# A change to a kernel

A Trainium2 kernel in raw Bass. Each change is traced through the code before it is run; then its result is given, and at the end why.

## The inputs

The reference program's inputs, by name, type and shape:

~~~text
L0_attn_x: float32 [1, 4096, 256]
L0_attn_W_in: float32 [256, 800]
L0_attn_conv_k: float32 [4, 1, 288]
L0_attn_theta: float32 [1, 1, 32, 8, 8]
L0_attn_decay_slopes: float32 [28]
L0_attn_anchor_slopes: float32 [4]
L0_attn_score_scale: float32 [32]
L0_attn_W_re: float32 [8, 8]
L0_attn_W_im: float32 [8, 8]
L0_attn_norm_scale: float32 [16]
L0_attn_W_out: float32 [256, 256]
L0_ffn_w_router: float32 [8, 256]
L0_ffn_w1_stack: float32 [8, 256, 256]
L0_ffn_w2_stack: float32 [8, 256, 256]
L0_ffn_ws1: float32 [512, 256]
L0_ffn_ws2: float32 [256, 512]
~~~

## The kernel

This version passes the check below. Parts that the changes do not touch are left out, as marked.

~~~python
import math
from contextlib import ExitStack
import numpy as np
import concourse.bass as bass
from concourse import mybir
F32 = mybir.dt.float32
F32R = mybir.dt.float32r
I32 = mybir.dt.int32
U32 = mybir.dt.uint32
ALU = mybir.AluOpType
ACT = mybir.ActivationFunctionType
AX = mybir.AxisListType
P = 128
TOKENS, D = 4096, 256
TILES = TOKENS // P
CB = D // P
# ... lines 17 to 21 left out
GROUPS = TILES // GT
GN = GT * P
K, H, M, KQ, TAPS = 32, 8, 8, 4, 4
NDECAY = 28
KH = K * H
CH = K * H * M
HM = H * M
REP = K // KQ
QW = KQ * HM
MEM = KH + K
# ... lines 32 to 39 stand in the diff
MAGIC = 12582912.0
LOG2E = 1.0 / math.log(2.0)
LN2_HI = 0.693359375
LN2_LO = math.log(2.0) - LN2_HI
# ... lines 44 to 53 stand in the diff
    def leave(self, passes):
        assert self.n - self.start == self.per, (self.n - self.start, self.per)
# ... lines 56 to 65 stand in the diff
def build(nc, a):
    with ExitStack() as top:
        def sem(name):
            return top.enter_context(nc.semaphore(name))
        def sb(stack, name, shape, dt=F32):
            return stack.enter_context(nc.sbuf_tensor(name, shape, dt))
        k = {}
        k["x"] = sb(top, "x_all", [P, TILES * D])
        for part in ("hi", "lo"):
            k["w1" + part] = sb(top, "w1" + part, [P, CB * FALL], F32R)
            k["wr" + part] = sb(top, "wr" + part, [P, CB * E], F32R)
            k["wo" + part] = sb(top, "wo" + part, [P, CB * D], F32R)
            k["wc" + part] = sb(top, "wc" + part, [P, CB * TAPS * MEM], F32R)
            k["wq" + part] = sb(top, "wq" + part, [P, CB * 2 * QW], F32R)
        k["theta"] = sb(top, "theta_turns", [P, CH])
# ... lines 81 to 83 left out
        k["ones"] = sb(top, "ones", [P, P])
        k["ones2"] = sb(top, "ones2", [2, P], F32R)
        k["slope"] = sb(top, "neg_slope", [P, K])
        k["sscale"] = sb(top, "score_scale", [P, K])
        k["pos"] = sb(top, "pos_all", [P, TILES])
        k["dist"] = sb(top, "dist_all", [P, TILES])
        k["iota8"] = sb(top, "iota8", [P, E])
        k["st"] = sb(top, "bn_all", [P, TILES * 6])
        k["mean"] = sb(top, "mean_all", [P, TILES])
        k["rstd"] = sb(top, "rstd_all", [P, TILES])
# ... lines 94 to 100 stand in the diff
    def sem(name):
        taken.append(nc.alloc_semaphore(name=name))
        return taken[-1]
    part(sem)
    nc.clear_and_free_semaphores(taken)
    nc.all_engine_barrier()
def rsqrt_rows(ch, v, k, tmp):
    st = k["st"][:, :].rearrange("p (n s) -> p n s", s=6)
    var, t, y = tmp[:, 0:TILES], tmp[:, TILES:2 * TILES], k["rstd"][:, :]
    ch.link(v.tensor_tensor(t, st[:, :, 1], st[:, :, 4], ALU.subtract))
    ch.link(v.tensor_tensor(t, t, t, ALU.mult))
    ch.link(v.tensor_tensor(var, st[:, :, 2], st[:, :, 5], ALU.add))
    ch.link(v.tensor_scalar(var, var, 1.0 / D, EPS, ALU.mult, ALU.add))
    ch.link(v.scalar_tensor_tensor(var, t, 0.25, var, ALU.mult, ALU.add))
# ... lines 115 to 123 left out
def setup(nc, a, k, sem, sb):
    SW = 2560
    with ExitStack() as c:
# ... lines 127 to 131 left out
        zeros, zeroed, slots_zeroed = sb(c, "zeros", [P, 8 * D]), sem("zeroed"), sem("slots_zeroed")
        ipos = sb(c, "ipos", [P, TILES], I32)
        tmp = sb(c, "root_tmp", [P, 2 * TILES])
        weights_in = [sem(f"weights_in{i}") for i in range(3)]
        smalls_in, x_in = sem("smalls_in"), [sem(f"x_in{g}") for g in range(GROUPS)]
        hi_done, lo_done = sem("w_hi_done"), sem("w_lo_done")
        folded, sp_exp, consts, g_chain = sem("folded"), sem("sp_exp"), sem("consts"), sem("setup_pool_chain")
        v_chain, sp_in = sem("setup_dve_chain"), sem("softplus_in")
# ... lines 140 to 147 left out
        with nc.Block() as block:
            @block.sync
            def _(sp):
# ... lines 151 to 153 left out
                sp.wait_ge(zeroed, 1)
                zv = a["slots_x"].rearrange("(n p) d -> p n d", p=P)
                for i in range(SLOT_TILES // 8):
                    sp.dma_start(zv[:, 8 * i:8 * (i + 1), :], zeros[:, :].rearrange("p (n d) -> p n d", d=D)).then_inc(slots_zeroed, 16)
                for i, (n, src, _) in enumerate(loads):
                    if i >= 3:
                        sp.wait_ge(lo_done, i - 2)
                    sp.dma_start(stage[i % 3][:, 0:n].rearrange("p (c f) -> p c f", c=src.shape[1]),
                                 src).then_inc(weights_in[i % 3], 16)
                sp.wait_ge(lo_done, NL)
                winv = a["w_mem"].rearrange("(c p) f -> p c f", p=P)
                sp.dma_start(stage[0][:, 0:CB * MEM].rearrange("p (c f) -> p c f", c=CB), winv).then_inc(smalls_in, 16)
# ... lines 166 to 168 left out
                sp.wait_ge(slots_zeroed, 16 * (SLOT_TILES // 8))
            @block.gpsimd
            def _(g):
# ... lines 172 to 180 left out
                g.memset(k["ones2"][:, :].bitcast(F32), 1.0).then_inc(consts, 1)
                g.iota(ipos[:, :], pattern=[[P, TILES]], base=0, channel_multiplier=1).then_inc(consts, 1)
            @block.scalar
            def _(act):
                bc = lambda ap: ap.partition_broadcast(P)
                act.dma_start(convb[:, :], bc(a["conv_k"])).then_inc(smalls_in, 16)
                act.dma_start(k["theta"][:, :], bc(a["theta"])).then_inc(smalls_in, 16)
# ... lines 188 to 190 left out
                act.dma_start(small[:, 4 * H:4 * H + K], bc(a["slopes"])).then_inc(smalls_in, 16)
                act.dma_start(k["sscale"][:, :], bc(a["score_scale"])).then_inc(smalls_in, 16)
                for i, (n, _, (hi, lo)) in enumerate(loads):
                    act.wait_ge(weights_in[i % 3], 16 * (i // 3 + 1))
                    act.activation(hi, stage[i % 3][:, 0:n], ACT.Copy).then_inc(hi_done, 1)
# ... lines 196 to 198 left out
                for j in range(TAPS):
                    act.wait_ge(folded, j + 1)
                    act.activation(k["wchi"][:, :].rearrange("p (c j f) -> p c j f", c=CB, j=TAPS)[:, :, j, :],
                                   qstage[:, 0:CB * MEM].rearrange("p (c f) -> p c f", c=CB),
                                   ACT.Copy).then_inc(hi_done, 1)
                act.wait_ge(folded, TAPS + 1)
                act.activation(k["wqhi"][:, :], qstage[:, :], ACT.Copy).then_inc(hi_done, 1)
            @block.vector
            def _(v):
# ... lines 208 to 217 left out
                for i, (n, _, (hi, lo)) in enumerate(loads):
                    v.wait_ge(weights_in[i % 3], 16 * (i // 3 + 1))
                    v.wait_ge(hi_done, i + 1)
                    v.tensor_tensor(lo, stage[i % 3][:, 0:n], hi.bitcast(F32), ALU.subtract).then_inc(lo_done, 1)
                v.wait_ge(consts, 2)
                ch.link(v.tensor_copy(k["pos"][:, :], ipos[:, :]))
                ch.link(v.tensor_scalar(k["dist"][:, :], k["pos"][:, :], -1.0, float(TOKENS - 1), ALU.mult, ALU.add))
                v.wait_ge(smalls_in, 16 * 10)
                ch.link(v.tensor_scalar(k["theta"][:, :], k["theta"][:, :], 1.0 / (2.0 * math.pi), None, ALU.mult))
# ... lines 227 to 243 left out
                ch.link(v.tensor_scalar(k["slope"][:, :], q, -1.0, None, ALU.mult))
                wm = stage[0][:, 0:CB * MEM].rearrange("p (c f) -> p c f", c=CB)
                for j in range(TAPS):
# ... lines 247 to 253 left out
                    v.tensor_tensor(k["wclo"][:, :].rearrange("p (c j f) -> p c j f", c=CB, j=TAPS)[:, :, j, :],
                                    qstage[:, 0:CB * MEM].rearrange("p (c f) -> p c f", c=CB),
                                    k["wchi"][:, :].bitcast(F32).rearrange("p (c j f) -> p c j f", c=CB, j=TAPS)[:, :, j, :],
                                    ALU.subtract).then_inc(lo_done, 1)
                v.wait_ge(lo_done, NL + TAPS)
# ... lines 259 to 264 left out
                for cb in range(CB):
# ... lines 266 to 275 left out
                    last = v.tensor_tensor(q2, q2, t, ALU.add)
                    if cb < CB - 1:
                        ch.link(last)
                last.then_inc(folded, 1)
                v.wait_ge(folded, TAPS + 1)
                v.wait_ge(hi_done, NL + TAPS + 1)
                v.tensor_tensor(k["wqlo"][:, :], qstage[:, :], k["wqhi"][:, :].bitcast(F32),
                                ALU.subtract).then_inc(lo_done, 1)
def ffn(nc, a, k, sem, sb, ph, store):
    with ExitStack() as c:
# ... lines 286 to 289 left out
        route(nc, a, k, t, sem, sb, ph + "r_")
        shared(nc, a, k, t, sem, sb, ph + "s_", 0, scatter=True)
        experts(nc, a, k, t, sem, sb, ph + "e_")
        shared(nc, a, k, t, sem, sb, ph + "c_", GROUPS // 2, scatter=False)
        finish(nc, a, k, sem, sb, ph + "z_", store)
# ... lines 295 to 297 left out
def route(nc, a, k, t, sem, sb, ph):
    with ExitStack() as c:
        s = lambda n: sem(ph + n)
# ... lines 301 to 308 left out
        ge, den = (sb(c, ph + n, [P, TILES]) for n in ("ge", "den"))
        W = TILES * E
        oh = [sb(c, f"{ph}oh{j}", [P, W]) for j in range(TOP)]
        both, run, pos, one = (sb(c, ph + n, [P, W]) for n in ("both", "run", "pos", "one"))
# ... lines 313 to 317 left out
        psT = [c.enter_context(nc.psum_tensor(f"{ph}psT{i}", [P, GN], F32)) for i in range(CB)]
# ... lines 319 to 323 left out
        FU = FE // P
        with nc.Block() as block:
            @block.tensor
            def _(pe):
# ... lines 328 to 348 left out
                pe.matmul(psC[:, 0:W], k["ones"][:, :], both[:, :], start=True, stop=True).then_inc(ranks_ready, 1)
            @block.scalar
            def _(act):
                with act.Fori(0, GROUPS) as it:
                    for cb in range(CB):
                        act.wait_ge(xT_ready, it * CB + (cb + 1))
                        act.activation(xh[:, cb * GN:(cb + 1) * GN], psT[cb][:, :], ACT.Copy).then_inc(xh_ready, 1)
                act.wait_ge(gap_ready, 1)
                act.activation(ge[:, :], den[:, :], ACT.Exp).then_inc(exp_ready, 1)
# ... lines 358 to 439 left out
            def _(g):
                g.iota(tile_no[:, :], pattern=[[1, SLOT_TILES]], base=0, channel_multiplier=0).then_inc(iota_ready, 1)
                for u in range(UNITS):
                    cols = slice(u * FU * D, (u + 1) * FU * D)
# ... lines 444 to 456 left out
def shared(nc, a, k, t, sem, sb, ph, g0, scatter):
    HALF = GROUPS // 2
    ST = TILES // HALF
    FSB, F0 = FS // P, E * FE // P
    with ExitStack() as c:
# ... lines 462 to 466 left out
        rows = [sb(c, f"{ph}rows{i}", [P, D if scatter else TOP * D]) for i in range(ST)]
        slot_now = sb(c, ph + "slot_now", [P, ST * TOP], U32)
        idle = sb(c, ph + "idle", [1, ST + 4])
        psT = [c.enter_context(nc.psum_tensor(f"{ph}psT{i}", [P, GN], F32)) for i in range(CB)]
# ... lines 471 to 478 left out
        with nc.Block() as block:
# ... lines 480 to 527 left out
            def _(v):
                X = k["x"]
# ... lines 530 to 537 left out
                def fill(it, i):
                    normalise(v, k, it * ST + i, rows[i][:, :]).then_inc(rows_ready, 1)
# ... lines 540 to 544 left out
                def group(it, last):
                    for cb in range(CB):
                        v.wait_ge(xh_ready, it * CB + (cb + 1))
                        v.tensor_tensor(xl[:, cb * GN:(cb + 1) * GN], psT[cb][:, :],
                                        xh[:, cb * GN:(cb + 1) * GN].bitcast(F32), ALU.subtract).then_inc(xl_ready, 1)
                    for f in range(FSB + 1):
# ... lines 551 to 557 left out
                        if f:
                            v.wait_ge(hh_ready, it * FSB + f)
                            v.tensor_tensor(hl[f - 1][:, :], h[(f - 1) % 2][:, :], hh[f - 1][:, :].bitcast(F32),
                                            ALU.subtract).then_inc(hl_ready, 1)
# ... lines 562 to 564 left out
                    for q in range(2):
                        v.wait_ge(out_ready, 2 * it + (q + 1))
                        xs = X[:, bass.ds((g0 + it) * GT * D + q * 2 * D, 2 * D)]
                        v.scalar_tensor_tensor(xs, psO[q][:, :], 0.5, xs, ALU.mult, ALU.add).then_inc(out_added, 1)
# ... lines 569 to 576 left out
                    else:
                        for i in range(ST):
# ... lines 579 to 581 left out
                            for j in range(TOP):
                                v.scalar_tensor_tensor(xs, rows[i][:, j * D:(j + 1) * D], t["gate"][:, bass.ds(n + j * TILES, 1)],
                                                       xs, ALU.mult, ALU.add).then_inc(rows_ready, 1)
                                v.wait_ge(rows_ready, it * (ST * TOP) + (TOP * i + j + 1))
                            v.bn_stats(k["st"][:, bass.ds(n * 6, 6)], xs).then_inc(stats_done, 1)
# ... lines 587 to 593 left out
            def _(g):
# ... lines 595 to 599 left out
                with g.Fori(0, HALF) as it:
# ... lines 601 to 614 left out
                    g.tensor_tensor(idle[:, ST + 3:ST + 4], idle[:, 0:1], idle[:, 1:2], ALU.add).then_inc(slots_taken, 1)
def experts(nc, a, k, t, sem, sb, ph):
    PAIRS = SLOT_TILES // 2
    PW = 2 * D
    with ExitStack() as c:
        s = lambda n: sem(ph + n)
# ... lines 621 to 637 left out
        def ahead(n, by):
            return not isinstance(n, int) or 0 <= n + by < PAIRS
        def quarter(block, tile):
            return slice(block * D + tile * P, block * D + (tile + 1) * P)
        with nc.Block() as block:
# ... lines 643 to 695 left out
            def _(act):
                def step(n, par):
                    if ahead(n, 2):
                        act.wait_ge(xT_ready, n + 3)
                        need(act, up_ready, n + 1)
                        act.activation(xh[par][:, :], psX[:, :], ACT.Copy).then_inc(xh_ready, 1)
# ... lines 702 to 705 left out
                    if ahead(n, 0):
                        act.wait_ge(hT_ready, n + 1)
                        need(act, down_ready, n - 1)
                        act.activation(hh[par][:, :], psH[:, :], ACT.Copy).then_inc(hh_ready, 1)
                steps(act, step)
            @block.vector
            def _(v):
                def step(n, par):
                    if ahead(n, 2):
                        v.wait_ge(xh_ready, n + 3)
                        need(v, up_ready, n + 1)
                        v.tensor_tensor(xl[par][:, :], psX[:, :], xh[par][:, :].bitcast(F32), ALU.subtract).then_inc(xl_ready, 1)
# ... lines 718 to 722 left out
                    if ahead(n, 0):
                        v.wait_ge(hh_ready, n + 1)
                        need(v, down_ready, n - 1)
                        v.tensor_tensor(hl[par][:, :], psH[:, :], hh[par][:, :].bitcast(F32), ALU.subtract).then_inc(hl_ready, 1)
# ... lines 727 to 733 left out
            def _(sp):
                xv = a["slots_x"].rearrange("(n i p) d -> n p i d", p=P, i=2)
                yv = a["slots_y"].rearrange("(n i p) d -> n p i d", p=P, i=2)
                def load(n, par):
                    sp.dma_start(xs[par][:, :].rearrange("p (i d) -> p i d", i=2),
                                 xv[bass.ds(n, 1)].rearrange("o p i d -> (o p) i d")).then_inc(xs_in[par], 16)
                load(0, 0)
                load(1, 1)
                def step(n, par):
                    if ahead(n, 4):
                        sp.wait_ge(xT_ready, n + 3)
                        load(n + 4, par)
                    if ahead(n, -1):
                        sp.wait_ge(out_ready, n)
# ... lines 748 to 756 left out
                for par in range(2):
                    sp.wait_ge(stored[par], 16 * (PAIRS // 2))
def finish(nc, a, k, sem, sb, ph, store):
    with ExitStack() as c:
        s = lambda n: sem(ph + n)
        tmp = sb(c, ph + "root_tmp", [P, 2 * TILES])
        chain, stored = s("dve_chain"), s("stored")
        with nc.Block() as block:
            if store:
                @block.sync
                def _(sp):
# ... lines 768 to 771 left out
                    sp.wait_ge(stored, 16 * GROUPS)
# ... lines 773 to 777 left out
def attention(nc, a, k, sem, sb):
    X = k["x"]
    TWO_PI = 2.0 * math.pi
    XC = P + TAPS
    with ExitStack() as c:
        s = lambda n: sem("at_" + n)
        xn = sb(c, "at_xn", [P, D])
        xh, xl = ([sb(c, f"at_{n}{i}", [P, CB * XC], F32R) for i in range(2)] for n in ("xh", "xl"))
        turns = sb(c, "at_turns", [P, CH])
        feat = [sb(c, f"at_feat{i}", [P, 2 * CH]) for i in range(2)]
# ... lines 788 to 796 stand in the diff
        pow2 = sb(c, "at_pow2", [P, K], I32)
        y2 = sb(c, "at_y2", [P, 2 * KH])
        y = sb(c, "at_y", [P, KH])
        ys = y
        yh, yl = (sb(c, "at_" + n, [P, KH], F32R) for n in ("yh", "yl"))
        rden = sb(c, "at_rden", [P, 2 * K])
        tmp = sb(c, "at_rt", [P, 2 * TILES])
        ps = lambda n: c.enter_context(nc.psum_tensor("at_ps" + n, [P, 512], F32))
        psT, psK, psQ, psY = ps("T"), ps("K"), ps("Q"), ps("Y")
        psS = [ps(f"S{i}") for i in range(4)]
        den = psY[:, 0:K]
        xT_ready, mem_ready, q_ready, yT_ready = s("xT_ready"), s("mem_ready"), s("q_ready"), s("yT_ready")
        den_ready, sums_ready, out_ready = s("den_ready"), s("sums_ready"), s("out_ready")
        xh_ready, yh_ready, whole_ready, tanh_ready = s("xh_ready"), s("yh_ready"), s("whole_ready"), s("tanh_ready")
        feat_ready, row_ready, q_copied, silu_ready = s("feat_ready"), s("row_ready"), s("q_copied"), s("silu_ready")
# ... lines 812 to 818 stand in the diff
            for n in range(-4, 2):
                step(n, n % 2)
            with eng.Fori(0, pairs) as it:
                if chain:
                    chain.enter(it, per)
# ... lines 824 to 829 left out
        def has(n):
            return not isinstance(n, int) or 0 <= n < TILES
        def first(n):
            return isinstance(n, int) and n == 0
        def ahead(n, by):
            return not isinstance(n, int) or 0 <= n + by < TILES
        with nc.Block() as block:
            @block.tensor
            def _(pe):
                def step(n, par):
                    odd = 1 - par
                    def transposes():
                        if ahead(n, 3):
                            pe.wait_ge(xn_ready, n + 4)
                            need(pe, xl_ready, n + 3)
                            for cb in range(CB):
                                ins = pe.transpose(psT[:, cb * P:(cb + 1) * P], xn[:, cb * P:(cb + 1) * P], k["ident"][:, :])
                            ins.then_inc(xT_ready, 1)
                        if ahead(n, -1):
# ... lines 849 to 854 stand in the diff
                    def project_out():
                        if not ahead(n, -1):
                            return
                        pe.wait_ge(yh_ready, n)
                        pe.wait_ge(yl_ready, n)
                        i = 0
                        for cb in range(CB):
                            for yp, wp in ((yh, "hi"), (yl, "hi"), (yh, "lo")):
# ... lines 863 to 866 left out
                    def project_in():
# ... lines 868 to 874 left out
                        for cb in range(CB):
                            for xp, wp in parts:
                                ins = pe.matmul(psQ[:, :], xp[:, cb * XC + TAPS - 1:cb * XC + TAPS - 1 + P],
                                                k["wq" + wp][:, cb * 2 * QW:(cb + 1) * 2 * QW],
# ... lines 879 to 881 left out
                        need(pe, mem_read, n + 3)
                        total, i = CB * TAPS * 3, 0
                        for cb in range(CB):
                            for j in range(TAPS):
                                for xp, wp in parts:
                                    ins = pe.matmul(psK[:, 0:MEM], xp[:, cb * XC + j:cb * XC + j + P],
                                                    k["wc" + wp][:, (cb * TAPS + j) * MEM:(cb * TAPS + j + 1) * MEM],
                                                    start=(i == 0), stop=(i == total - 1))
# ... lines 890 to 907 stand in the diff
                            if e == OUT_AFTER:
                                project_out()
                                pe.wait_ge(p_ready, n + 1)
                                last = pe.matmul(den, k["tri"][:, :], pw[par][:, :], start=True, stop=first(n))
                                if not first(n):
                                    last = pe.matmul(den, k["ones2"][:, :], carry[:, 2 * CH:ROW], start=False, stop=True)
                                last.then_inc(den_ready, 1)
# ... lines 915 to 920 left out
            def _(act):
                ch = Chain(act, a_chain)
                def step(n, par):
                    odd = 1 - par
                    def rows(lo, hi):
                        if not (has(n) and ahead(n, 1)):
# ... lines 927 to 941 stand in the diff
                        x3 = [t[:, :].rearrange("p (c t) -> p c t", c=CB) for t in xh]
                        if isinstance(n, int) and n == -3:
                            ch.link(act.activation(x3[odd][:, :, 0:TAPS - 1], psT[:, 0:CB * (TAPS - 1)].rearrange(
                                "p (c t) -> p c t", c=CB), ACT.Copy, scale=0.0))
                        else:
                            act.wait_ge(xh_ready, n + 3)
                            ch.link(act.activation(x3[odd][:, :, 0:TAPS - 1],
                                                   x3[par][:, :, P:P + TAPS - 1].bitcast(F32), ACT.Copy))
                        act.activation(x3[odd][:, :, TAPS - 1:TAPS - 1 + P],
                                       psT[:, 0:D].rearrange("p (c t) -> p c t", c=CB), ACT.Copy).then_inc(xh_ready, 1)
                    if ahead(n, -1):
                        act.wait_ge(yT_ready, n)
                        need(act, out_ready, n - 1)
                        act.activation(yh[:, :], psY[:, 0:KH], ACT.Copy).then_inc(yh_ready, 1)
                    rows(2, 4)
                    if ahead(n, 1):
# ... lines 958 to 973 stand in the diff
                ch = Chain(v, v_chain)
                lp, t0, k2, rem, th, t1, t2, _ = (ex[:, i * K:(i + 1) * K] for i in range(8))
# ... lines 976 to 1068 stand in the diff
                steps(v, step, ch, 2 * DVE_LINKS)
                ch.link(v.memset(tmp[:, 0:1], 0.0))
                rsqrt_rows(ch, v, k, tmp)
            @block.gpsimd
# ... lines 1073 to 1078 stand in the diff
                        g.wait_ge(p_ready, n + 2)
                        for i, part in enumerate((1, 0)):
                            g.wait_ge(feat_ready, 2 * n + 3 + i)
# ... lines 1082 to 1110 stand in the diff
    from concourse.bass_utils import run_bass_kernel_spmd
    g = {n[3:]: np.asarray(v) for n, v in inputs.items()}
    nk = KH + K
    w_in = g["attn_W_in"]
    wq = w_in[:, nk:].reshape(D, KQ, H, M, 2)
    arrays = {
# ... lines 1117 to 1122 left out
        "w_qre": wq[..., 0].reshape(D, QW),
# ... lines 1124 to 1141 left out
~~~

## The check

Each version is built for the chip and then run in the instruction-level simulator with its race detector on. The run must end, and the outputs must be finite and agree with the reference within bounds. A version can fail by a data race, a semaphore race, a deadlock, NaN or inf, wrong values, a read of memory that it has not written, or a refusal by the build. The simulator fills memory that was never written with NaN and refuses most reads of bytes that still belong to an earlier tile. The race detector takes semaphore waits and drains, with what follows from them, as order. Queue order serves between TensorE's matmuls and transposes, except in the row-tile case below; on another engine it does not order a compute instruction's write after an earlier compute instruction's read, whatever the distance. It also counts as data races, when nothing orders them, two engines on one PSUM bank and 32-partition quadrant, reads included; two matmuls from different row tiles of one tiling mode into one bank and quadrant; and two Pool instructions in which different Q7 cores both read or both write the same 16 partitions, the cores being counted from each operand's start partition. A wait on an engine's compute instruction covers its earlier compute instructions. Most reads of SBUF or PSUM bytes last written under another tensor's name are refused, padding included.

## Change 1, to the kernel above

~~~diff
--- before.py
+++ after.py
@@ -32,8 +32,8 @@
 CHUNK = REP * HM
 CHUNKS = 2 * KQ
 ROW = 2 * CH + K
-RP = 96
-RW = ROW // RP
+RW = 32
+HALF = (CH // RW, (CH + K) // RW)
 EPS = 1e-5
 TOP = 2
 SLOT_TILES = (TOP * TOKENS + E * (P - 1)) // P // 2 * 2 + 2
@@ -44,10 +44,14 @@
 class Chain:
     def __init__(self, eng, sem):
         self.eng, self.sem, self.base, self.n = eng, sem, 0, 0
-    def link(self, ins):
+    def mark(self, ins):
         ins.then_inc(self.sem, 1)
         self.n += 1
-        self.eng.wait_ge(self.sem, self.base + self.n)
+        return self.base + self.n
+    def wait(self, mark):
+        self.eng.wait_ge(self.sem, mark)
+    def link(self, ins):
+        self.wait(self.mark(ins))
     def enter(self, it, per):
         self.start, self.per, self.before = self.n, per, self.base
         self.base = it * per
@@ -56,10 +60,12 @@
         self.base = 0
         self.n = self.start + self.per * passes
 ACT_LINKS, DVE_LINKS = 2, 17
-OUT_AFTER = 5
+OUT_AFTER = 7
 def chunk_cols(e):
     lo = (1 - e // KQ) * CH + (e % KQ) * CHUNK
     return lo, lo + CHUNK
+def row_cols(e):
+    return e * CHUNK, (e + 1) * CHUNK
 def need(eng, sem, value):
     if not (isinstance(value, int) and value <= 0):
         eng.wait_ge(sem, value)
@@ -94,7 +100,7 @@
         setup(nc, a, k, sem, sb)
         k["moved"] = {ph: [sem(f"{ph}_moved{i}") for i in range(2 * TILES // GROUPS)] for ph in ("f1s", "f1c", "f2s", "f2c")}
         with_semaphores(nc, lambda sem: ffn(nc, a, k, sem, sb, "f1", store=False))
-        attention(nc, a, k, sem, sb)
+        with_semaphores(nc, lambda sem: attention(nc, a, k, sem, sb))
         with_semaphores(nc, lambda sem: ffn(nc, a, k, sem, sb, "f2", store=True))
 def with_semaphores(nc, part):
     taken = []
@@ -788,9 +794,9 @@
         qs = [sb(c, f"at_qs{i}", [P, 2 * QW]) for i in range(2)]
         prod = sb(c, "at_prod", [P, 2 * CHUNK])
         srow = sb(c, "at_srow", [P, ROW])
-        crow = sb(c, "at_crow", [RP, RW])
-        split = sb(c, "at_split", [RP, 2 * RW], F32R)
-        ones, ones_set = sb(c, "at_ones", [RP, RW]), s("ones_set")
+        crow = [sb(c, f"at_crow{i}", [HALF[i], RW]) for i in range(2)]
+        split = [sb(c, f"at_split{i}", [HALF[i], 2 * RW], F32R) for i in range(2)]
+        ones, ones_set = sb(c, "at_ones", [HALF[1], RW]), s("ones_set")
         carry = sb(c, "at_carry", [2, ROW], F32R)
         pw = [sb(c, f"at_p{i}", [P, K]) for i in range(2)]
         ex = sb(c, "at_exp", [P, 8 * K])
@@ -812,7 +818,8 @@
         xn_ready, xl_ready, turns_ready, mem_read = s("xn_ready"), s("xl_ready"), s("turns_ready"), s("mem_read")
         rem_ready, p_ready, frac_ready, prod_done = s("rem_ready"), s("p_ready"), s("frac_ready"), s("prod_done")
         den_read, y_ready, yl_ready, x_added = s("den_read"), s("y_ready"), s("yl_ready"), s("x_added")
-        v_ready, split_ready, row_moved, carry_in = s("v_ready"), s("split_ready"), s("row_moved"), s("carry_in")
+        v_ready = s("v_ready")
+        split_ready, row_moved, carry_in = ([s(f"{n}{i}") for i in range(2)] for n in ("split_ready", "row_moved", "carry_in"))
         v_chain, a_chain = s("dve_chain"), s("act_chain")
         def steps(eng, step, chain=None, per=0):
             pairs = (TILES - 6) // 2
@@ -849,6 +856,8 @@
                             pe.wait_ge(silu_ready, n)
                             need(pe, x_added, n - 1)
                             pe.wait_ge(den_read, n)
+                            if has(n):
+                                pe.wait_ge(row_ready, 9 * n)
                             for cb in range(CB):
                                 ins = pe.transpose(psY[:, cb * P:(cb + 1) * P], ys[:, cb * P:(cb + 1) * P], k["ident"][:, :])
                             ins.then_inc(yT_ready, 1)
@@ -890,18 +899,18 @@
                                     i += 1
                         ins.then_inc(mem_ready, 1)
                     if has(n):
-                        if not first(n):
-                            pe.wait_ge(carry_in, 32 * n)
                         for e in range(CHUNKS):
                             if e % KQ == 0:
+                                if not first(n):
+                                    pe.wait_ge(carry_in[e // KQ], 32 * n)
                                 pe.wait_ge(v_ready, 2 * n + e // KQ + 1)
                             need(pe, prod_done, 8 * n + (e - 3))
                             if ahead(n, 1) or e < 4:
-                                need(pe, row_ready, 8 * n + (e - 3))
+                                need(pe, row_ready, 9 * n + (e - 3) - (0 if e > 3 or first(n) else 1))
                             cols = slice(*chunk_cols(e))
                             last = pe.matmul(psS[e % 4][:, :], k["tri"][:, :], feat[par][:, cols], start=True, stop=first(n))
                             if not first(n):
-                                last = pe.matmul(psS[e % 4][:, :], k["ones2"][:, :], carry[:, cols], start=False, stop=True)
+                                last = pe.matmul(psS[e % 4][:, :], k["ones2"][:, :], carry[:, slice(*row_cols(e))], start=False, stop=True)
                             last.then_inc(sums_ready, 1)
                             if e == 1:
                                 transposes()
@@ -927,15 +936,17 @@
                             return
                         for e in range(lo, hi):
                             act.wait_ge(prod_done, 8 * n + (e + 1))
-                            if e == 0:
-                                need(act, row_moved, 16 * n)
-                            act.activation(srow[96:P, slice(*chunk_cols(e))], psS[e % 4][96:P, :], ACT.Copy).then_inc(row_ready, 1)
+                            if e % KQ == 0:
+                                need(act, row_moved[e // KQ], 16 * n)
+                            act.activation(srow[96:P, slice(*row_cols(e))], psS[e % 4][96:P, :], ACT.Copy).then_inc(row_ready, 1)
                     f = feat[odd]
                     if ahead(n, 1):
                         act.wait_ge(frac_ready, n + 2)
-                        ch.link(act.activation(f[:, 0:CH], f[:, CH:2 * CH], ACT.Abs))
+                        whole_abs = ch.mark(act.activation(f[:, 0:CH], f[:, CH:2 * CH], ACT.Abs))
+                    rows(0, 2)
+                    if ahead(n, 1):
+                        ch.wait(whole_abs)
                         act.activation(f[:, CH:2 * CH], f[:, CH:2 * CH], ACT.Sin, scale=-TWO_PI).then_inc(feat_ready, 1)
-                    rows(0, 2)
                     if ahead(n, 3):
                         act.wait_ge(xT_ready, n + 4)
                         need(act, mem_ready, n + 2)
@@ -958,16 +969,19 @@
                         act.activation(f[:, 0:CH], f[:, 0:CH], ACT.Sin, scale=-TWO_PI,
                                        bias=k["halfpi"][:, 0:1]).then_inc(feat_ready, 1)
                     rows(4, 8)
-                    if ahead(n, 2):
+                    if has(n) and ahead(n, 1):
+                        act.wait_ge(den_read, n + 1)
+                        need(act, x_added, n)
+                        act.activation(srow[96:P, 2 * CH:ROW], den[96:P, :], ACT.Copy).then_inc(row_ready, 1)
+                    if ahead(n, 2):
+                        act.wait_ge(rem_ready, n + 3)
+                        act.activation(ex[:, 4 * K:5 * K], ex[:, 3 * K:4 * K], ACT.Tanh, scale=0.5).then_inc(tanh_ready, 1)
                         act.wait_ge(q_ready, n + 3)
                         need(act, prod_done, 8 * n + 8)
                         act.activation(qs[par][:, :], psQ[:, :], ACT.Copy).then_inc(q_copied, 1)
                     if has(n):
                         act.wait_ge(y_ready, n + 1)
                         act.activation(ys[:, :], y[:, :], ACT.Silu).then_inc(silu_ready, 1)
-                    if ahead(n, 2):
-                        act.wait_ge(rem_ready, n + 3)
-                        act.activation(ex[:, 4 * K:5 * K], ex[:, 3 * K:4 * K], ACT.Tanh, scale=0.5).then_inc(tanh_ready, 1)
                 steps(act, step, ch, 2 * ACT_LINKS)
             @block.vector
             def _(v):
@@ -976,93 +990,137 @@
                 y2v = y2[:, :].rearrange("p (c f) -> p c f", c=2)
                 def step(n, par):
                     odd = 1 - par
-                    def products(lo, hi):
-                        for e in range(lo, hi) if has(n) else ():
-                            part, q = 1 - e // KQ, e % KQ
-                            v.wait_ge(sums_ready, 8 * n + (e + 1))
-                            if e == 0:
-                                v.wait_ge(q_copied, n + 1)
-                            v.tensor_tensor(prod[:, (e % 2) * CHUNK:(e % 2 + 1) * CHUNK].rearrange("p (r f) -> p r f", r=REP),
-                                            psS[e % 4][:, :].rearrange("p (r f) -> p r f", r=REP),
-                                            qs[par][:, part * QW + q * HM:part * QW + (q + 1) * HM].unsqueeze(1).to_broadcast([P, REP, HM]),
-                                            ALU.mult).then_inc(prod_done, 1)
-                            if e % 2 == 1:
-                                v.wait_ge(prod_done, 8 * n + (e + 1))
-                                ch.link(v.tensor_reduce(y2v[:, part, (q - 1) * HM:(q + 1) * HM],
-                                                        prod[:, :].rearrange("p (c m) -> p c m", m=M), AX.X, ALU.add))
-                    products(0, 4)
+                    def product(e):
+                        if not has(n):
+                            return
+                        part, q = 1 - e // KQ, e % KQ
+                        v.wait_ge(sums_ready, 8 * n + (e + 1))
+                        if e == 0:
+                            v.wait_ge(q_copied, n + 1)
+                        v.tensor_tensor(prod[:, (e % 2) * CHUNK:(e % 2 + 1) * CHUNK].rearrange("p (r f) -> p r f", r=REP),
+                                        psS[e % 4][:, :].rearrange("p (r f) -> p r f", r=REP),
+                                        qs[par][:, part * QW + q * HM:part * QW + (q + 1) * HM].unsqueeze(1).to_broadcast([P, REP, HM]),
+                                        ALU.mult).then_inc(prod_done, 1)
+                    def total(e):
+                        part, q = 1 - e // KQ, e % KQ
+                        v.wait_ge(prod_done, 8 * n + (e + 1))
+                        return ch.mark(v.tensor_reduce(y2v[:, part, (q - 1) * HM:(q + 1) * HM],
+                                                       prod[:, :].rearrange("p (c m) -> p c m", m=M), AX.X, ALU.add))
+                    product(0)
+                    product(1)
+                    if has(n):
+                        summed = total(1)
+                    if ahead(n, 2):
+                        v.wait_ge(mem_ready, n + 3)
+                        need(v, frac_ready, n + 2)
+                        v.tensor_tensor(turns[:, :].rearrange("p (c m) -> p c m", m=M),
+                                        psK[:, 0:KH].unsqueeze(2).to_broadcast([P, KH, M]),
+                                        k["theta"][:, :].rearrange("p (c m) -> p c m", m=M), ALU.mult).then_inc(turns_ready, 1)
+                        v.tensor_tensor(t0, psK[:, KH:MEM], k["sscale"][:, :], ALU.mult).then_inc(mem_read, 1)
+                    if has(n):
+                        ch.wait(summed)
+                    product(2)
+                    if ahead(n, 2):
+                        v.wait_ge(mem_read, n + 3)
+                        m = ch.mark(v.tensor_scalar(t0, t0, 20.0, -20.0, ALU.min, ALU.max))
+                    product(3)
+                    if ahead(n, 2):
+                        ch.wait(m)
+                        v.scalar_tensor_tensor(lp[:, 0:NDECAY], k["slope"][:, 0:NDECAY], k["dist"][:, bass.ds(n + 2, 1)],
+                                               t0[:, 0:NDECAY], ALU.mult, ALU.add)
+                        m = ch.mark(v.scalar_tensor_tensor(lp[:, NDECAY:K], k["slope"][:, NDECAY:K],
+                                                           k["pos"][:, bass.ds(n + 2, 1)], t0[:, NDECAY:K], ALU.mult, ALU.add))
+                    if has(n):
+                        summed = total(3)
+                    if ahead(n, 2):
+                        ch.wait(m)
+                        m = ch.mark(v.tensor_scalar(k2, lp, LOG2E, MAGIC, ALU.mult, ALU.add))
                     if ahead(n, 3):
                         v.wait_ge(xh_ready, n + 4)
                         need(v, mem_ready, n + 2)
                         x3 = [t[:, :].rearrange("p (c t) -> p c t", c=CB) for t in xl]
                         h3 = xh[odd][:, :].rearrange("p (c t) -> p c t", c=CB)
                         if isinstance(n, int) and n == -3:
-                            ch.link(v.memset(x3[odd][:, :, 0:TAPS - 1].bitcast(F32), 0.0))
+                            before = ch.mark(v.memset(x3[odd][:, :, 0:TAPS - 1].bitcast(F32), 0.0))
                         else:
                             v.wait_ge(xl_ready, n + 3)
-                            ch.link(v.tensor_copy(x3[odd][:, :, 0:TAPS - 1],
-                                                  x3[par][:, :, P:P + TAPS - 1].bitcast(F32)))
+                            before = ch.mark(v.tensor_copy(x3[odd][:, :, 0:TAPS - 1],
+                                                           x3[par][:, :, P:P + TAPS - 1].bitcast(F32)))
+                        ch.wait(before)
                         v.tensor_tensor(x3[odd][:, :, TAPS - 1:TAPS - 1 + P],
                                         psT[:, 0:D].rearrange("p (c t) -> p c t", c=CB),
                                         h3[:, :, TAPS - 1:TAPS - 1 + P].bitcast(F32), ALU.subtract).then_inc(xl_ready, 1)
+                    if ahead(n, 2):
+                        ch.wait(m)
+                        m = ch.mark(v.tensor_scalar(k2, k2, -MAGIC, None, ALU.add))
                     if ahead(n, -1):
                         v.wait_ge(yh_ready, n)
                         v.tensor_tensor(yl[:, :], psY[:, 0:KH], yh[:, :].bitcast(F32), ALU.subtract).then_inc(yl_ready, 1)
-                    products(4, 6)
+                    if has(n):
+                        ch.wait(summed)
+                    product(4)
+                    if ahead(n, 2):
+                        ch.wait(m)
+                        m = ch.mark(v.scalar_tensor_tensor(rem, k2, -LN2_HI, lp, ALU.mult, ALU.add))
+                    product(5)
+                    if ahead(n, 2):
+                        ch.wait(m)
+                        v.scalar_tensor_tensor(rem, k2, -LN2_LO, rem, ALU.mult, ALU.add).then_inc(rem_ready, 1)
+                    if has(n):
+                        summed = total(5)
+                    if ahead(n, 2):
+                        v.wait_ge(rem_ready, n + 3)
+                        m = ch.mark(v.tensor_scalar(k2, k2, -127.0, 127.0, ALU.max, ALU.add))
+                    if has(n):
+                        ch.wait(summed)
+                    product(6)
+                    if ahead(n, 2):
+                        ch.wait(m)
+                        raised = ch.mark(v.tensor_scalar(pow2[:, :], k2, 8388608.0, None, ALU.mult))
+                    product(7)
+                    if ahead(n, 2):
+                        v.wait_ge(turns_ready, n + 3)
+                        need(v, sums_ready, 8 * (n + 1))
+                        v.tensor_scalar(feat[par][:, 0:CH], turns[:, :], MAGIC, -MAGIC, ALU.add, ALU.add).then_inc(whole_ready, 1)
                     if has(n):
                         v.wait_ge(den_ready, n + 1)
-                        if ahead(n, 1):
-                            need(v, row_moved, 16 * n)
-                            v.tensor_copy(srow[96:P, 2 * CH:ROW], den[96:P, :])
                         v.tensor_scalar(rden[:, 0:K], den, 1e-4, None, ALU.max).then_inc(den_read, 1)
                     if ahead(n, -1):
                         v.wait_ge(out_ready, n)
                         xs = X[:, bass.ds((n - 1) * D, D)]
                         v.tensor_tensor(xs, psY[:, D:2 * D], xs, ALU.add).then_inc(x_added, 1)
-                    products(6, 8)
-                    if ahead(n, 2):
-                        v.wait_ge(mem_ready, n + 3)
-                        need(v, frac_ready, n + 2)
-                        v.tensor_tensor(turns[:, :].rearrange("p (c m) -> p c m", m=M),
-                                        psK[:, 0:KH].unsqueeze(2).to_broadcast([P, KH, M]),
-                                        k["theta"][:, :].rearrange("p (c m) -> p c m", m=M), ALU.mult).then_inc(turns_ready, 1)
-                        v.tensor_tensor(t0, psK[:, KH:MEM], k["sscale"][:, :], ALU.mult).then_inc(mem_read, 1)
-                        v.wait_ge(turns_ready, n + 3)
-                        need(v, sums_ready, 8 * (n + 1))
-                        v.tensor_scalar(feat[par][:, 0:CH], turns[:, :], MAGIC, -MAGIC, ALU.add, ALU.add).then_inc(whole_ready, 1)
                     if has(n):
+                        summed = total(7)
                         v.wait_ge(den_read, n + 1)
-                        ch.link(v.reciprocal(rden[:, K:2 * K], rden[:, 0:K]))
-                        ch.link(v.tensor_tensor(y2[:, 0:KH], y2[:, 0:KH], y2[:, KH:2 * KH], ALU.add))
+                        inverse = ch.mark(v.reciprocal(rden[:, K:2 * K], rden[:, 0:K]))
+                        ch.wait(summed)
+                        summed = ch.mark(v.tensor_tensor(y2[:, 0:KH], y2[:, 0:KH], y2[:, KH:2 * KH], ALU.add))
+                    if ahead(n, 2):
+                        v.wait_ge(tanh_ready, n + 3)
+                        m = ch.mark(v.tensor_scalar(t1, th, -1.0, 1.0, ALU.mult, ALU.add))
+                    if has(n):
+                        ch.wait(inverse)
+                        ch.wait(summed)
                         need(v, yT_ready, n)
                         v.tensor_tensor(y[:, :].rearrange("p (k h) -> p k h", h=H),
                                         y2[:, 0:KH].rearrange("p (k h) -> p k h", h=H),
                                         rden[:, K:2 * K].unsqueeze(2).to_broadcast([P, K, H]), ALU.mult).then_inc(y_ready, 1)
                     if ahead(n, 2):
-                        v.wait_ge(mem_read, n + 3)
-                        ch.link(v.tensor_scalar(t0, t0, 20.0, -20.0, ALU.min, ALU.max))
-                        v.scalar_tensor_tensor(lp[:, 0:NDECAY], k["slope"][:, 0:NDECAY], k["dist"][:, bass.ds(n + 2, 1)],
-                                               t0[:, 0:NDECAY], ALU.mult, ALU.add)
-                        ch.link(v.scalar_tensor_tensor(lp[:, NDECAY:K], k["slope"][:, NDECAY:K],
-                                                       k["pos"][:, bass.ds(n + 2, 1)], t0[:, NDECAY:K], ALU.mult, ALU.add))
-                        ch.link(v.tensor_scalar(k2, lp, LOG2E, MAGIC, ALU.mult, ALU.add))
-                        ch.link(v.tensor_scalar(k2, k2, -MAGIC, None, ALU.add))
-                        ch.link(v.scalar_tensor_tensor(rem, k2, -LN2_HI, lp, ALU.mult, ALU.add))
-                        v.scalar_tensor_tensor(rem, k2, -LN2_LO, rem, ALU.mult, ALU.add).then_inc(rem_ready, 1)
-                        ch.link(v.tensor_scalar(k2, k2, -127.0, 127.0, ALU.max, ALU.add))
-                        ch.link(v.tensor_scalar(pow2[:, :], k2, 8388608.0, None, ALU.mult))
+                        ch.wait(m)
+                        m = ch.mark(v.reciprocal(t2, t1))
                     if ahead(n, 4):
                         need(v, xT_ready, n + 4)
                         v.tensor_scalar(xn[:, :], X[:, bass.ds((n + 4) * D, D)], k["mean"][:, bass.ds(n + 4, 1)],
                                         k["rstd"][:, bass.ds(n + 4, 1)], ALU.subtract, ALU.mult).then_inc(xn_ready, 1)
+                    if ahead(n, 2):
+                        ch.wait(m)
+                        m = ch.mark(v.scalar_tensor_tensor(t1, th, 1.0, t2, ALU.add, ALU.mult))
                     if ahead(n, -1):
                         v.wait_ge(x_added, n)
                         v.bn_stats(k["st"][:, bass.ds((n - 1) * 6, 6)], X[:, bass.ds((n - 1) * D, D)])
                     if ahead(n, 2):
-                        v.wait_ge(tanh_ready, n + 3)
-                        ch.link(v.tensor_scalar(t1, th, -1.0, 1.0, ALU.mult, ALU.add))
-                        ch.link(v.reciprocal(t2, t1))
-                        ch.link(v.scalar_tensor_tensor(t1, th, 1.0, t2, ALU.add, ALU.mult))
+                        ch.wait(m)
+                        ch.wait(raised)
                         need(v, den_ready, n + 1)
                         need(v, v_ready, 2 * (n + 1))
                         v.tensor_tensor(pw[par][:, :], t1, pow2[:, :].bitcast(F32), ALU.mult).then_inc(p_ready, 1)
@@ -1073,6 +1131,15 @@
             def _(g):
                 g.memset(ones[:, :], 1.0).then_inc(ones_set, 1)
                 g.wait_ge(ones_set, 1)
+                def split_row(n, i):
+                    if has(n) and ahead(n, 1):
+                        rows = HALF[i]
+                        g.wait_ge(row_moved[i], 16 * n + 16)
+                        need(g, carry_in[i], 32 * n)
+                        g.tensor_tensor(split[i][:, 0:RW], crow[i][:, :], ones[0:rows, :], ALU.mult).then_inc(split_ready[i], 1)
+                        g.wait_ge(split_ready[i], 2 * n + 1)
+                        g.tensor_tensor(split[i][:, RW:2 * RW], crow[i][:, :], split[i][:, 0:RW].bitcast(F32),
+                                        ALU.subtract).then_inc(split_ready[i], 1)
                 def step(n, par):
                     odd = 1 - par
                     if ahead(n, 1):
@@ -1082,29 +1149,25 @@
                             f = feat[odd][:, part * CH:(part + 1) * CH].rearrange("p (k f) -> p k f", k=K)
                             g.tensor_tensor(f, f, pw[odd][:, :].unsqueeze(2).to_broadcast([P, K, HM]),
                                             ALU.mult).then_inc(v_ready, 1)
-                    if has(n) and ahead(n, 1):
-                        g.wait_ge(row_moved, 16 * n + 16)
-                        need(g, carry_in, 32 * n)
-                        g.tensor_tensor(split[:, 0:RW], crow[:, :], ones[:, :], ALU.mult).then_inc(split_ready, 1)
-                        g.wait_ge(split_ready, 2 * n + 1)
-                        g.tensor_tensor(split[:, RW:2 * RW], crow[:, :], split[:, 0:RW].bitcast(F32),
-                                        ALU.subtract).then_inc(split_ready, 1)
+                    split_row(n, 0)
                     if ahead(n, 2):
                         g.wait_ge(whole_ready, n + 3)
                         g.tensor_tensor(feat[par][:, CH:2 * CH], feat[par][:, 0:CH], turns[:, :],
                                         ALU.subtract).then_inc(frac_ready, 1)
+                    split_row(n, 1)
                 steps(g, step)
             @block.sync
             def _(sp):
                 def step(n, par):
                     if has(n) and ahead(n, 1):
-                        sp.wait_ge(row_ready, 8 * n + 8)
-                        sp.dma_start(crow[:, :], srow[P - 1:P, :].rearrange("o (r w) -> o r w", r=RP)).then_inc(row_moved, 16)
-                        sp.wait_ge(split_ready, 2 * n + 2)
-                        sp.wait_ge(sums_ready, 8 * n + 8)
-                        for i in range(2):
-                            sp.dma_start(carry[i:i + 1, :].bitcast(F32).rearrange("o (r w) -> o r w", r=RP),
-                                         split[:, i * RW:(i + 1) * RW].bitcast(F32)).then_inc(carry_in, 16)
+                        for i, copied in enumerate((KQ, CHUNKS + 1)):
+                            lo, hi = i * CH, i * CH + HALF[i] * RW
+                            sp.wait_ge(row_ready, 9 * n + copied)
+                            sp.dma_start(crow[i][:, :], srow[P - 1:P, lo:hi].rearrange("o (r w) -> o r w", r=HALF[i])).then_inc(row_moved[i], 16)
+                            sp.wait_ge(split_ready[i], 2 * n + 2)
+                            for part in range(2):
+                                sp.dma_start(carry[part:part + 1, lo:hi].bitcast(F32).rearrange("o (r w) -> o r w", r=HALF[i]),
+                                             split[i][:, part * RW:(part + 1) * RW].bitcast(F32)).then_inc(carry_in[i], 16)
                 steps(sp, step)
 def kernel(**inputs):
     import concourse.bacc as bacc
~~~

### Trace

1. Hunks in order.
   - Constants: `RP=96` and `RW=ROW//RP` become `RW=32` and `HALF`.
   - `Chain` gains `mark`/`wait`. `OUT_AFTER` goes from 5 to 7. `row_cols` is new.
   - `attention` runs under `with_semaphores`.
   - `crow`, `split`, `split_ready`, `row_moved`, `carry_in` become pairs.
   - PE: transposes gain a `row_ready` wait, `carry_in` is split per half, and the row_ready count becomes 9 per tile.
   - ACT: `srow` columns follow `row_cols`, the den copy moves from DVE to ACT, Abs is marked, and Tanh moves earlier.
   - DVE: the step is interleaved. Pool: `split_row` twice. SP: two halves.

2. Shapes. CH = 32·8·8 = 2048, K = 32, ROW = 4128. HALF = (64, 2080//32 = 65). Half 0 covers columns 0:2048 and half 1 covers 2048:4128, which is 65·32 = 2080. `ones` is [65,32], and `ones[0:rows]` serves both. CHUNK = REP·HM = 8·64 = 512, CHUNKS = 8, KQ = 4. `row_cols(0..3)` fills 0:2048, 4..7 fills 2048:4096, and den fills 4096:4128. The row order follows e, while feat uses `chunk_cols`; carry is read by `row_cols(e)`, so the two agree. Den's carry is `carry[:, 2*CH:ROW]`, unchanged. The shapes close.

3. Do the chain counts still match `DVE_LINKS = 17`, with `assert self.n - self.start == self.per`? Marks in a middle step: total(1), t0 clamp, lp, total(3), k2, before, k2−MAGIC, rem, total(5), k2 max, raised, total(7), inverse, y2 sum, t1, reciprocal, t1 product. That is 17. ACT marks: Abs and the xh edge, 2. Both match.

4. Does a later mark share v_chain with an unfinished earlier one, making a wait that different increments can meet? For `summed` of total(1), the wait value is base+1 and the later marks have not been issued. For total(3), its mark is 4; marks 5 (k2), 6 (before), 7 follow before `ch.wait(summed)`. All increments come from one in-order engine, where a wait on a later instruction covers earlier ones; `ch.wait(before)` at 6 already passed 4. Increments arrive in DVE completion order (strict FIFO), so a value names one instruction. Closed by the single-engine owner.

5. Row_ready on ACT: rows(0,2), rows(2,4), rows(4,8), then den: 9 per tile. PE waits with n=1: e=0 waits 9−3−1 = 5, e=3 waits 9+0−1 = 8, e=4 waits 9+1 = 10. psS[0] at e=0 of tile 1 was last used by tile 0's chunk 4, whose copy is the fifth, value 5. e=3 needs chunk 7, value 8. e=4 needs tile 1's chunk 0, value 10. For tile 0, e=4 waits 1. Last tile n=31: rows exist through n=30, total 9·31 = 279; e=3 waits 279−1 = 278, and e≥4 is skipped. These hold. `prod_done` waits 8n+e−3 stay.

6. Does the den copy on ACT collide with others in psY? ACT waits den_read n+1, so DVE's rden is finished, then x_added n, since tile n−1's psY D:2D read must be done. PE next writes psY by transposes in step n+1, guarded by `row_ready >= 9*n'` with n' = n+1, covering den's copy. But project_out(n) at e=7 writes psY[D:2D], before den's matmul on the same queue; out_ready(n), then x_added waits out_ready n. Both precede den_ready on PE. DVE reads rden, then xs add, both DVE. ACT waits x_added n, the count produced in step n. So DVE has finished before ACT reads. For the next step, yl reads psY after yh, which follows yT_ready, later than row_ready. At n=32 `has` is false, but n=31 had no den copy since `ahead(31,1)` fails; the wait at n=31 is 279, which den of tile 30 meets. The bank is serialized.

7. PE order in step n: e=1 transposes wait `silu_ready n`, `den_read n`, `row_ready 9n`. ACT supplies silu(n−1) and the ninth copy in step n−1. ACT step n−1 at rows(4,8) waits prod_done 8(n−1)+8, then den_read n and x_added n−1: DVE does these after product(7) of step n−1. No dependence on PE's step n there? In DVE, before den comes `need(v, sums_ready, 8*n)` from step n−1, i.e. all of tile n−1, satisfied. Good.

8. ACT order within step n: frac(n+2), Abs, rows(0,2), Sin, xh (xT_ready n+4), yh (yT_ready n), rows(2,4), second Sin, rows(4,8), den, Tanh (rem_ready n+3), qs (q_ready n+3), Silu. DVE: product 0 and 1 need sums 1, 2; total; then `mem_ready n+3`; product(2), product(3); xh_ready n+4. Is mem_ready(n+3) before product 2 a cycle? mem's matmuls in project_in for x tile n+2 need xl_ready n+3, from DVE step n−1. `need(pe, mem_read, n+3)` belongs to a later projection with lead unprinted; the call position is among omitted lines 915–920. At step n PE's project_in reads the xh/xl pair: with transposes leading 3 at step n, xl n+4 is produced by step n, and `mem_read n+3` is awaited in step n, so project_in in step n makes mem_ready n+4. Then DVE's mem_ready n+3 comes from PE step n−1. Does that work with the new mem_read position? PE step n waits mem_read n+3, which DVE makes early in step n. Closed.

9. DVE's `frac_ready n+2` for turns: Pool makes it in step n−1 after split_row 0, before split_row 1. split_row(n−1,0) waits row_moved[0] 16n, needing SP and row_ready 9(n−1)+4, which are ACT rows of step n−1. ACT's step n−1 rows(2,4) follow xT_ready n+3 and yT_ready n−1, which PE's e=1 of step n−1 provides. Closed. SP processes half 0, then half 1 in order, and half 1's split waits Pool's frac(n+1 tile) with whole_ready n+2, made by DVE after product(7), with no dependence on SP's own step n−1. Closed.

10. Does the carry overwrite race with PE's reads? The old code had `sp.wait_ge(sums_ready, 8*n+8)` before writing carry; it is removed. Half 0 of carry (columns 0:2048) is read by tile n's chunks 0–3. SP writes it after split_ready[0] 2n+2, which follows row_moved[0] and row_ready 9n+4, ACT's copy of chunk 3 after prod_done 8n+4, after sums_ready 8n+4, incremented by the ones2 matmul reading the carry. Transitively ordered. Half 1: row_ready 9n+9 follows den_read n+1, den_ready n+1, the den matmul; and all eight chunks. Ordered.

11. srow reuse: ACT e=0 waits row_moved[0] 16n, e=4 row_moved[1] 16n; den's write follows e=4 on the same queue after that wait. crow[i] rewrite at n+1: SP waited split_ready[i] 2n+2, both reads. split[i] rewrite: Pool waits carry_in[i] 32n. The two carry DMAs share one semaphore, and 32n is reached only by all; the next pair is issued after split_ready, which needs carry_in 32n. row_moved similarly serial. PE waits carry_in[i] 32n before chunk 0 and chunk 4; den's carry is covered by index 1.

12. DVE feat write, `feat[par][:,0:CH]` after `sums_ready 8(n+1)`: moved to right after product(7), still guarded. Pool reads feat[odd]; ACT's Abs is on feat[odd]: it reads CH:2CH and writes 0:CH after frac_ready n+2. Sin overwrites CH:2CH after `ch.wait(whole_abs)`. Pool's frac of feat[par] reads whole, closed by whole_ready n+3. Pool reads turns, DVE rewrites after frac_ready n+2.

13. ex slices: k2 clamp writes k2 after `rem_ready n+3`, whose readers precede it. pow2 is written at raised: its last reader, pw of step n−1, is a DVE write-after-read across instructions. Queue order alone does not count on DVE; later waits such as mem_ready or `ch.wait(m)` on later DVE marks cover earlier instructions. lp writes follow a waited clamp mark of step n, covering step n−1. rem's write: Tanh's read in step n−1 was waited by tanh_ready. th: Tanh writes slot 4 after rem_ready n+3; the earlier reader t1 product of step n−1 precedes rem on DVE. t1 write in step n: pw's read of t1 is older than waited marks. t0 write (mem_ready): reader lp of step n−1 was waited. rden write: the y multiply of step n−1 reads rden; marks of step n waited since. y2 total(1) of step n writes the first half of part 1, within columns KH:2KH; the y2 sum mark of n−1 was waited. prod slot reuse: product(2) after `ch.wait(summed)`, product(4) and (6) likewise, product(0) of n+1 after total(7) was waited. product(3) writes slot 1 after the same wait.

14. The y product reads t1-independent data; `need(v, yT_ready, n)` stands. Tanh moved ahead of Silu: tanh_ready needs DVE rem, before den; DVE waits tanh before y_ready, and ACT's Tanh before Silu needs den_read, x_added, rem. But qs lies after Tanh, needing prod_done 8n+8 and q_ready n+3, with no DVE wait on it until step n+1. x_added needs out_ready n, from OUT_AFTER=7 project_out, needing yh_ready n and yl_ready n: yl comes before product(4) in DVE, after xh_ready n+4. sums for chunk 7 are issued before project_out. No cycle.

15. Startup: n=−1, den `has` false; `row_ready 9*0` at n=0 lies under `ahead(n,-1)`, false. n=1 is the first. In Fori, `has(n)` is true for dynamic n; steps −4..1 are peeled. `with_semaphores` adds clearing after attention; the DMA completion is awaited only if consumed: the last carry_in (tile 30, 32·31) is waited by PE at n=31 for both halves. Row_moved is waited by Pool. Every DMA finishes before the clear, and the Block end plus following lines order it.

16. Weighing. The SBUF footprint grows slightly: two crow/split pairs of 128 and 256 bytes against 43-column ones, roughly level. The riskiest new access is SP's write of `carry` without the sums wait, closed by the `row_ready` → `prod_done` → `sums_ready` path; next is ACT's read of `den`, closed by `den_read`, `x_added` and PE's `row_ready 9*n`. The remaining doubt is the unprinted tail of the PE step and the semaphore clear. The forecast is a pass.

Verdict before the run: it passes the check (chance of passing: 77 in 100).

### Result

The version passed the check.

## Why change 1 passed

A near version failed with a data race:

~~~text
PsumBankConflict: PSUM bank conflict (core 0): Activation READ(at_psY) and the earlier DVE READ(at_psY) both use PSUM bank 3, partitions 96-127, and nothing orders them: the earlier instruction is DVE instruction #877 and engine Activation is only synchronized with DVE instructions through #876.
Prior Instruction I-4789 : DVE TensorTensor wait:S[at_out_ready]>=1 out=[dt.float32@x_all_set:[[8192, 128], [1, 256]]] in=[dt.float32@at_psY_set+256:[[512, 128], [1, 256]], dt.float32@x_all_set:[[8192, 128], [1, 256]]] op=AluOpType.add  update:S[at_x_added]++1
[cut]
~~~

From that version to this one:

~~~diff
--- before.py
+++ after.py
@@ -972,4 +972,5 @@
                     if has(n) and ahead(n, 1):
                         act.wait_ge(den_read, n + 1)
+                        need(act, x_added, n)
                         act.activation(srow[96:P, 2 * CH:ROW], den[96:P, :], ACT.Copy).then_inc(row_ready, 1)
                     if ahead(n, 2):
@@ -1083,5 +1084,4 @@
                         v.tensor_scalar(feat[par][:, 0:CH], turns[:, :], MAGIC, -MAGIC, ALU.add, ALU.add).then_inc(whole_ready, 1)
                     if has(n):
-                        summed = total(7)
                         v.wait_ge(den_ready, n + 1)
                         v.tensor_scalar(rden[:, 0:K], den, 1e-4, None, ALU.max).then_inc(den_read, 1)
@@ -1091,4 +1091,5 @@
                         v.tensor_tensor(xs, psY[:, D:2 * D], xs, ALU.add).then_inc(x_added, 1)
                     if has(n):
+                        summed = total(7)
                         v.wait_ge(den_read, n + 1)
                         inverse = ch.mark(v.reciprocal(rden[:, K:2 * K], rden[:, 0:K]))
~~~

The easiest place to break was the denominator row's copy. The change moves it from the Vector engine to ScalarE: `act.activation(srow[96:P, 2 * CH:ROW], den[96:P, :], ACT.Copy)`. `den` is `psY[:, 0:K]`, and the Vector engine's residual add reads `psY[:, D:2 * D]` in the same bank, across all partitions. The columns are disjoint, but the check counts two engines on one bank and quadrant, reads included; the Trainium skill's PSUM page measures ScalarE-read against VectorE-read as a collision.

`act.wait_ge(den_read, n + 1)` covers the Vector engine only through the `rden` instruction, which comes before the add. `need(act, x_added, n)` covers the add itself. The near version lacks that line. Its message names the ScalarE read of `at_psY` and DVE instruction #877, the add waiting for `S[at_out_ready]>=1` (so n = 1), with ScalarE synchronized only through #876, likely the `rden` instruction. No earlier tile could show it: at n = 0 there is no add.

From the other side, `pe.wait_ge(row_ready, 9 * n)` keeps the next transposes out of the bank until the ninth copy.

The moved `total(7)` touches `prod` and `y2`, not this bank.

On a chip. No chip run of this version is shown, and a pass in the simulator leaves that open.

The trace in hindsight. The forecast was right. Step 6 decided it: it asked whether the `den` copy meets another engine in psY and closed it with `den_read`, `x_added` and PE's `row_ready`; the near version's message confirms the middle one.

Step 14 is false at "no DVE wait on it until step n+1": the copy in step n raises `q_copied` to n + 3, and `product(0)` waits for n + 1 of its own step, so the wait comes in step n + 2. The no-cycle finding stands. Step 13 errs in a detail: PE raises `mem_ready` to n + 3 in its step n - 1, and by the printed lines nothing it has waited for by then comes after the Vector engine's `pw` of that step, so `mem_ready` does not cover that read of `pow2`; the `ch.wait` calls of step n do, and the finding stands.

Step 8 placed `project_in` from partly left-out lines, and step 15 leaned on the Block's end; the run's pass settles both for the simulator. The link counts of 17 and 2 and the `row_ready` values 5, 8, 10, 278 and 279 recount correctly.

To carry over. When a PSUM read moves to another engine, list every access to that bank and quadrant by the engine it left, disjoint columns and reads included, and check that the new reader waits for the last one and not only for the one sharing its data.
